# A change to a kernel

A Trainium2 kernel in raw Bass. Each change is traced through the code before it is run; then its result is given, and at the end why.

## The inputs

From the reference program:

~~~python
kernel_name = 'mk_xattn_ffn_d2_seqx_r8_8733a9'
~~~

The reference program's inputs, by name, type and shape:

~~~text
x: float32 [8, 128, 128]
ctx_1024: float32 [8, 128, 128]
L0_xattn_wqg: float32 [128]
L0_xattn_bqg: float32 [128]
L0_xattn_wkg: float32 [128]
L0_xattn_bkg: float32 [128]
L0_xattn_wvg: float32 [128]
L0_xattn_bvg: float32 [128]
L0_xattn_wql: float32 [128]
L0_xattn_bql: float32 [128]
L0_xattn_wkl: float32 [128]
L0_xattn_bkl: float32 [128]
L0_xattn_wvl: float32 [128]
L0_xattn_bvl: float32 [128]
L0_xattn_wp: float32 [128]
L0_xattn_bp: float32 [128]
L0_ffn_sim_matrix: float32 [128, 16]
L0_ffn_gates: float32 [16]
L0_ffn_q_proj: float32 [16, 128, 64]
L0_ffn_k_proj: float32 [16, 128, 64]
L0_ffn_v_proj: float32 [16, 128, 64]
L0_ffn_o_proj: float32 [16, 64, 128]
L1_xattn_Wk: float32 [128, 128]
L1_xattn_bk: float32 [128]
L1_xattn_Wq: float32 [128, 128]
L1_xattn_bq: float32 [128]
L1_xattn_Wc: float32 [128, 128]
L1_xattn_bc: float32 [128]
L1_ffn_Wg: float32 [128, 8]
L1_ffn_W1: float32 [8, 128, 176]
L1_ffn_W2: float32 [8, 128, 176]
L1_ffn_W3: float32 [8, 176, 128]
L1_ffn_Ws1: float32 [128, 352]
L1_ffn_Ws2: float32 [128, 352]
L1_ffn_Ws3: float32 [352, 128]
~~~

## The kernel

This version passes the check below. Parts that the changes do not touch are left out, as marked.

~~~python
from contextlib import ExitStack
import concourse.bass as bass
from concourse import mybir
F32 = mybir.dt.float32
F32R = mybir.dt.float32r
BF16 = mybir.dt.bfloat16
I32 = mybir.dt.int32
ALU = mybir.AluOpType
ACT = mybir.ActivationFunctionType
AX = mybir.AxisListType
NB = 8
T = 128
C = 128
H0, D0 = 4, 32
E0, HD = 16, 64
H1, D1 = 16, 8
E1, HID = 8, 176
HS = 2 * HID
HALF = NB // 2
EPS = 1e-5
NEG = -1e30
RUP = HS + E1 * HID
NSHARED = -(-HS // 128)
NROUTED = E1 * HID // 128
NCH = NSHARED + NROUTED
S0_SCALE = C ** -0.5
A_SCALE = HD ** -0.5
S1_SCALE = D1 ** -0.5
Q3 = 4 * NB + 2
F4 = Q3 + 4 * NB + 4
LAST = F4 + 2 * NCH + 3
WQG, BQG, WQL, BQL, WVG, BVG, WVL, BVL, WP = range(9)
R_BP, R_BC, R_BK, R_BQ = range(4)
def bc(ap, axis, n):
    a = ap.unsqueeze(axis)
    shape = list(a.shape)
    shape[axis] = n
    return a.to_broadcast(shape)
def diag(tile, start):
    a = tile.rearrange("p h c -> p (h c)")
    return bass.AP(a.tensor, a.offset + start, [list(a.ap[0]), [128 + D1, 8], [1, D1]])
def build(nc, x_d, ctx_d, ctxT_d, cols_d, rows_d, kv_d, wattn_d, wqkv_d, wo_d, wa_d, wb_d, wdn_d, wg_d, out_d):
    with ExitStack() as ctx:
        def sb(name, shape, dt=F32):
            return ctx.enter_context(nc.sbuf_tensor(name, shape, dt))
        def sem(name):
            return ctx.enter_context(nc.semaphore(name))
        xr = sb("xr", [T, NB, C])
        cx = sb("cx", [T, NB, C])
        cxT = sb("cxT", [C, NB * T])
# ... lines 51 to 55 left out
        kv = sb("kv", [C, 4, D0])
        wattn = sb("wattn", [C, 3, C])
        wqkv = sb("wqkv", [C, E0, 3 * HD])
        wo = sb("wo", [2 * HD, E0 // 2, C])
# ... lines 60 to 131 left out
        ry = sb("ry", [64, 2, T])
        yT = sb("yT", [C, 2, T])
        vT = exT[:, :, :].rearrange("p a n -> p (a n)").rearrange("p (v n) -> p v n", v=2)
        bd = ex[:, :, :].rearrange("p a n -> p (a n)").rearrange("p (v b n) -> p v b n", v=2, b=NB)
# ... lines 136 to 140 left out
        PB = [ctx.enter_context(nc.psum_tensor(f"bank{i}", [128, 512], F32)) for i in range(8)]
# ... lines 142 to 157 left out
        k1_used = sem("k1_used"); s_used = sem("s_used"); x1_ready = sem("x1_ready"); lg_used = sem("lg_used")
        x2_ready = sem("x2_ready"); kp_used = sem("kp_used"); x3_ready = sem("x3_ready"); xbc_ready = sem("xbc_ready")
        nmx_ready = sem("nmx_ready"); mixw_ready = sem("mixw_ready");
        k1_ready = sem("k1_ready"); sim2_ready = sem("sim2_ready"); simsum_ready = sem("simsum_ready")
        ssq_ready = sem("ssq_ready"); simr_ready = sem("simr_ready"); simn_ready = sem("simn_ready")
        egate_ready = sem("egate_ready"); vT_ready = sem("vT_ready")
        xn1_ready = sem("xn1_ready"); s_ready = sem("s_ready"); sc_ready = sem("sc_ready"); sce_ready = sem("sce_ready")
        bd_ready = sem("bd_ready"); att_ready = sem("att_ready")
        xn2_ready = sem("xn2_ready"); xn2T_ps = sem("xn2T_ps"); xn2T_ready = sem("xn2T_ready")
        lg_ps = sem("lg_ps"); gin_ready = sem("gin_ready"); gex_ready = sem("gex_ready")
        parts_ready = sem("parts_ready"); rwT_ps = sem("rwT_ps"); rwT_ready = sem("rwT_ready")
        rb_ready = sem("rb_ready"); hm_ready = sem("hm_ready"); qkv_done = sem("qkv_done")
        qk_ready = sem("qk_ready"); qkT_ps = sem("qkT_ps"); qkT_ready = sem("qkT_ready")
        s2_ps = sem("s2_ps"); s2_ready = sem("s2_ready"); p2_ready = sem("p2_ready"); pn_ready = sem("pn_ready")
        pT2_ps = sem("pT2_ps"); pT2_ready = sem("pT2_ready"); aT_ps = sem("aT_ps"); aT_ready = sem("aT_ready")
        mix_ready = sem("mix_ready"); o_ready = sem("o_ready")
        kp_ready = sem("kp_ready"); ksp_ready = sem("ksp_ready"); ksT_ps = sem("ksT_ps"); ks_ready = sem("ks_ready")
        xn3_ready = sem("xn3_ready"); xn3T_ps = sem("xn3T_ps"); xn3T_ready = sem("xn3T_ready")
        qp_ready = sem("qp_ready"); qsp_ready = sem("qsp_ready"); qsT_ps = sem("qsT_ps"); qs_ready = sem("qs_ready")
        km_ready = sem("km_ready"); vm_ready = sem("vm_ready")
        s3_ready = sem("s3_ready"); mx3_ready = sem("mx3_ready"); ex_ready = sem("ex_ready")
        exT_ps = sem("exT_ps"); exT_ready = sem("exT_ready"); pv_done = sem("pv_done")
        yT_ready = sem("yT_ready"); c_ready = sem("c_ready")
        xn4_ready = sem("xn4_ready"); xn4T_ps = sem("xn4T_ps"); xn4T_ready = sem("xn4T_ready")
        rt_ps = sem("rt_ps"); rt_used = sem("rt_used"); rin_ready = sem("rin_ready"); rex_ready = sem("rex_ready")
        wparts_ready = sem("wparts_ready"); wT_ps = sem("wT_ps"); wT_ready = sem("wT_ready")
        up_ready = sem("up_ready"); gated_ready = sem("gated_ready"); prod_ready = sem("prod_ready")
        hid_ready = sem("hid_ready"); down_done = sem("down_done");
        out_ready = sem("out_ready"); stored = sem("stored")
        def bs(hf):
            return slice(HALF * hf, HALF * hf + HALF)
        def head_rows(h):
            return slice(D0 * h, D0 * h + D0)
        def chunk_start(ch):
            return 128 * ch if ch < NSHARED else HS + 128 * (ch - NSHARED)
        def chunk_rows(ch):
            return chunk_start(ch + 1) - chunk_start(ch) if ch + 1 != NSHARED else HS - chunk_start(ch)
        def is_routed(k):
            return k % NCH >= NSHARED
        def n_routed(k):
            return NROUTED * (k // NCH) + max(k % NCH + 1 - NSHARED, 0)
        def routed_chunk(r):
            return (r - 1) // NROUTED * NCH + NSHARED + (r - 1) % NROUTED
        def tail(hf):
            return Q3 + 4 * (HALF * hf + HALF - 1) + (13 if hf else 15)
        def score_bank(u):
            return (0, 2, 7)[u % 3]
        def query_bank(b):
            return 7 if b < HALF else 6
        def pv_bank(b):
            return 4 if b % 2 == 0 else 5
        def router_bank(hf):
            return 5 if hf else 6
        def weights_in(hf):
            return tail(hf) + (6 if hf else 4)
        def b_read(eng, k):
            if is_routed(k):
                eng.wait_ge(prod_ready, n_routed(k))
            else:
                eng.wait_ge(hid_ready, k + 1)
        block = ctx.enter_context(nc.Block())
        @block.sync
        def _(sp):
            sp.dma_start(xr[:, bs(0), :], x_d[:, bs(0), :]).then_inc(ld_x[0], 16)
            sp.dma_start(colsim[:, :], cols_d).then_inc(ld_vec, 16)
            sp.dma_start(rowv[:, :], rows_d.partition_broadcast(128)).then_inc(ld_vec, 16)
            sp.dma_start(cx[:, bs(0), :], ctx_d[:, bs(0), :]).then_inc(ld_ctx[0], 16)
            sp.dma_start(xr[:, bs(1), :], x_d[:, bs(1), :]).then_inc(ld_x[1], 16)
            sp.dma_start(cx[:, bs(1), :], ctx_d[:, bs(1), :]).then_inc(ld_ctx[1], 16)
            sp.dma_start(cxT[:, :], ctxT_d).then_inc(ld_ctxT, 16)
            sp.dma_start(wqkv[:, :, :], wqkv_d).then_inc(ld_qkv, 16)
            sp.dma_start(wattn[:, :, :], wattn_d).then_inc(ld_attn, 16)
            sp.dma_start(wo[:, :, :], wo_d).then_inc(ld_o, 16)
            sp.dma_start(wa[:, :], wa_d).then_inc(ld_up, 16)
            sp.dma_start(wb[:, :], wb_d).then_inc(ld_up, 16)
            sp.dma_start(wg[:, :], wg_d).then_inc(ld_up, 16)
            short = NSHARED - 1
            sp.dma_start(wdn[:, 0:short, :], wdn_d[0:short * 128, :].rearrange("(k p) c -> p k c", p=128)).then_inc(ld_dn, 16)
            sp.dma_start(wdn[0:chunk_rows(short), short, :], wdn_d[short * 128:HS, :]).then_inc(ld_dn, 16)
            sp.dma_start(wdn[:, NSHARED:NCH, :], wdn_d[HS:RUP, :].rearrange("(k p) c -> p k c", p=128)).then_inc(ld_dn, 16)
            for hf in range(2):
                sp.wait_ge(out_ready, hf + 1)
                sp.dma_start(out_d[:, bs(hf), :], xr[:, bs(hf), :]).then_inc(stored, 16)
            sp.wait_ge(stored, 32)
        @block.gpsimd
        def _(pool):
            steps = [0]
            def link(ins):
                steps[0] += 1
                ins.then_inc(pool_step, 1)
                pool.wait_ge(pool_step, steps[0])
# ... lines 249 to 253 left out
            def power(dst, src, signal):
                nc.gpsimd.tensor_tensor(dst, src, m16[:, 0:src.shape[1]], ALU.pow).then_inc(signal, 1)
            def rstd_of(n, k, b0, b1):
                pool.wait_ge(ve_ready, n)
                power(rstd[:, k, b0:b1], ve[:, k, b0:b1], rstd_ready)
# ... lines 259 to 265 left out
            for hf in range(2):
                pool.wait_ge(xn1_ready, hf + 1)
                nc.gpsimd.tensor_tensor(xr[:, bs(hf), :], xr[:, bs(hf), :], bc(rows[:, R_BP, :], 1, HALF), ALU.add).then_inc(xbp_ready, 1)
            nc.gpsimd.memset(parts[:, :, :], 0.0).then_inc(zeroed, 1)
            for hf in range(2):
# ... lines 271 to 282 left out
            def fill_vm(b):
                if b >= 2:
                    pool.wait_ge(pv_done, 4 * (b - 1))
                for g in range(2):
                    ins = nc.gpsimd.tensor_copy(diag(vm[:, b % 2, 8 * g:8 * g + 8, :], 0),
                                                cx[:, b, 64 * g:64 * g + 64].rearrange("p (h i) -> p h i", i=D1))
                ins.then_inc(vm_ready, 1)
            def mask_k(b):
                pool.wait_ge(ks_ready, b + 1)
                if b >= 2:
                    pool.wait_ge(s3_ready, 4 * (b - 1))
                for g in range(4):
                    ins = nc.gpsimd.tensor_tensor(km[:, b % 2, g, :, :], bc(ks[:, b, g, :].bitcast(F32), 1, 4),
                                                  bc(hmask[:, :], 2, T), ALU.mult)
                ins.then_inc(km_ready, 1)
            def add_bc(b):
                pool.wait_ge(xn3_ready, b + 1)
                nc.gpsimd.tensor_tensor(xr[:, b, :], xr[:, b, :], rows[:, R_BC, :], ALU.add).then_inc(xbc_ready, 1)
            pool.wait_ge(ld_ctx[0], 16)
            pool.wait_ge(ld_ctx[1], 16)
# ... lines 303 to 318 left out
        def _(act):
# ... lines 320 to 342 left out
            def take_qkv(b):
                act.wait_ge(qkv_done, 4 * b + 4)
                if b >= 2:
                    act.wait_ge(aT_ps, b - 1)
                bank = PB[0 if b % 2 == 0 else 2]
                nc.scalar.activation(qk[:, b % 2, :], bank[:, 0:2 * HD], ACT.Copy)
                nc.scalar.activation(v2[:, b % 2, :, :], bc(bank[:, 2 * HD:3 * HD], 1, 2), ACT.Copy).then_inc(qk_ready, 1)
            def take_qkT(b):
                act.wait_ge(qkT_ps, b + 1)
                if b >= 2:
                    act.wait_ge(s2_ps, b - 1)
                nc.scalar.activation(qkT[:, b % 2, :, :].rearrange("p a t -> p (a t)"), PB[1][0:HD, 0:2 * T], ACT.Copy).then_inc(qkT_ready, 1)
            def exp2(b):
                act.wait_ge(s2_ready, b + 1)
                act.wait_ge(nmx_ready, b + 1)
                if b >= 2:
                    act.wait_ge(pT2_ps, b - 1)
                nc.scalar.activation(pn[:, b % 2, :], s2[:, b % 2, :], ACT.Exp, bias=nmx2[:, b:b + 1], scale=A_SCALE,
                                     accum_out=den2[:, b:b + 1]).then_inc(p2_ready, 1)
            def take_pT(b):
                act.wait_ge(pT2_ps, b + 1)
                if b >= 2:
                    act.wait_ge(aT_ps, b - 1)
                nc.scalar.activation(pT2[:, b % 2, :], PB[3][:, 0:T], ACT.Copy).then_inc(pT2_ready, 1)
            def take_aT(b):
                act.wait_ge(aT_ps, b + 1)
                if b >= 2:
                    act.wait_ge(mix_ready, 2 * (b - 1))
                nc.scalar.activation(aT[:, b % 2, :], PB[3][:, 0:T], ACT.Copy).then_inc(aT_ready, 1)
            def take_ks(b):
                act.wait_ge(ksT_ps, b + 1)
                nc.scalar.activation(ks[:, b, :, :].rearrange("p g t -> p (g t)"), PB[1][:, :], ACT.Copy).then_inc(ks_ready, 1)
            def take_xn3T(b):
                act.wait_ge(xn3T_ps, b + 1)
                if b >= 1:
                    act.wait_ge(qp_ready, b)
                nc.scalar.activation(xn3T[:, :], PB[query_bank(b)][:, 0:T], ACT.Copy).then_inc(xn3T_ready, 1)
            def take_qs(b):
                act.wait_ge(qsT_ps, b + 1)
                nc.scalar.activation(qs[:, b, :, :].rearrange("p g t -> p (g t)"), PB[query_bank(b)][:, :], ACT.Copy).then_inc(qs_ready, 1)
            def exp3(u):
                act.wait_ge(mx3_ready, u + 1)
                if u >= 4:
                    act.wait_ge(exT_ps, u - 3)
                for j in range(4):
                    last = nc.scalar.activation(ex[:, u % 4, T * j:T * j + T], PB[score_bank(u)][:, T * j:T * j + T],
                                                ACT.Exp, bias=mx3[:, u % 8, j:j + 1])
                last.then_inc(ex_ready, 1)
            def take_exT(v):
                act.wait_ge(exT_ps, v + 1)
                if v >= 4:
                    act.wait_ge(pv_done, v - 3)
                nc.scalar.activation(exT[:, v % 4, :], PB[1 if v % 2 == 0 else 3][:, :], ACT.Copy).then_inc(exT_ready, 1)
            def take_xn4T(hf):
                act.wait_ge(xn4T_ps, hf + 1)
                nc.scalar.activation(xn4T[:, 512 * hf:512 * hf + 512], PB[router_bank(hf)][:, :], ACT.Copy).then_inc(xn4T_ready, 1)
            def router_exp(hf):
                act.wait_ge(rin_ready, hf + 1)
                nc.scalar.activation(gex[:, 0:HALF, 0:E1], gin[:, 0:HALF, 0:E1], ACT.Exp).then_inc(rex_ready, 1)
            def take_wT(hf):
                act.wait_ge(wT_ps, hf + 1)
                nc.scalar.activation(wT[:, 512 * hf:512 * hf + 512], PB[router_bank(hf)][:, 0:256].bitcast(BF16), ACT.Copy).then_inc(wT_ready, 1)
            def silu(k):
                act.wait_ge(up_ready, k + 1)
                if k >= 2:
                    b_read(act, k - 2)
                n = chunk_rows(k % NCH)
                nc.scalar.activation(gated[0:n, k % 2, :], PB[0 if k % 2 == 0 else 2][0:n, :], ACT.Silu).then_inc(gated_ready, 1)
            for s in range(LAST):
                for b in range(NB):
# ... lines 413 to 426 left out
                    if s == 4 * b + 19:
                        take_qs(b)
                if 0 <= s - Q3 - 3 < 4 * NB:
                    take_exT(s - Q3 - 3)
                if 0 <= s - Q3 < 4 * NB:
                    exp3(s - Q3)
                for hf in range(2):
                    if s == tail(hf):
                        take_xn4T(hf)
                    if s == tail(hf) + 2:
                        router_exp(hf)
                    if s == weights_in(hf):
# ... lines 439 to 442 left out
        def _(dve):
            steps = [0]
            def link(ins):
                steps[0] += 1
                ins.then_inc(dve_step, 1)
                dve.wait_ge(dve_step, steps[0])
            V = nc.vector
            def stats(k, b0, b1):
                for b in range(b0, b1):
                    ins = V.bn_stats(st[:, k, b, :], xr[:, b, :])
                link(ins)
                for b in range(b0, b1):
                    ins = V.bn_aggr(mv[:, k, b, :], st[:, k, b, :])
                link(ins)
                V.tensor_scalar(ve[:, k, b0:b1], mv[:, k, b0:b1, 1], EPS, None, ALU.add).then_inc(ve_ready, 1)
            def normalise(dst, k, b0, b1, n, signal):
                dve.wait_ge(rstd_ready, n)
                for b in range(b0, b1):
                    ins = V.tensor_scalar(dst[:, b, :], xr[:, b, :], mv[:, k, b, 0:1], rstd[:, k, b:b + 1],
                                          ALU.subtract, ALU.mult)
                ins.then_inc(signal, 1)
            def first_of_max(f, l, vi, ti, e, n, w):
                link(V.tensor_reduce(gv[:, vi, 0:n], l, AX.X, ALU.max))
                link(V.tensor_tensor(ga[:, 0:n, 0:e], l, bc(gv[:, vi, 0:n], 2, e), ALU.is_equal))
                link(V.tensor_tensor(ga[:, 0:n, 0:e], ga[:, 0:n, 0:e], bc(w, 1, n), ALU.mult))
                link(V.tensor_reduce(gv[:, ti, 0:n], ga[:, 0:n, 0:e], AX.X, ALU.max))
                link(V.tensor_tensor(f, ga[:, 0:n, 0:e], bc(gv[:, ti, 0:n], 2, e), ALU.is_equal))
            def two_best(e, n):
                l, a, b = lg[:, 0:n, 0:e], f1[:, 0:n, 0:e], f2[:, 0:n, 0:e]
                w = order[:, E0 - e:E0]
                first_of_max(a, l, 0, 1, e, n, w)
                link(V.scalar_tensor_tensor(out=gin[:, 0:n, 0:e], in0=a, scalar=-1e30, in1=l, op0=ALU.mult, op1=ALU.add))
                first_of_max(b, gin[:, 0:n, 0:e], 2, 3, e, n, w)
                link(V.tensor_tensor(f1[:, 0:n, 0:e], a, b, ALU.add))
            def weigh(e, n, mask, into, b0):
                p = rw[:, 0:n, 0:e]
                link(V.tensor_tensor(p, gex[:, 0:n, 0:e], mask, ALU.mult))
                link(V.tensor_reduce(gv[:, 4, 0:n], p, AX.X, ALU.add))
                link(V.reciprocal(gv[:, 5, 0:n], gv[:, 4, 0:n]))
                link(V.tensor_tensor(p, p, bc(gv[:, 5, 0:n], 2, e), ALU.mult))
                for j in range(3):
                    part = into[:, b0:b0 + n, j * e:j * e + e]
                    ins = V.tensor_copy(part, p)
                    if j < 2:
                        link(ins)
                        link(V.tensor_tensor(p, p, part, ALU.subtract))
                return ins
            link(V.memset(ones[:, :], 1.0))
            c_ones_done = V.memset(wp2[:, :], 0.0)
# ... lines 492 to 496 left out
            dve.wait_ge(c_id, 1)
            V.tensor_reduce(part16[:, :], ident[:, 0:3 * E0].rearrange("p (m e) -> p e m", m=3), AX.X, ALU.add)
            V.tensor_reduce(part8[:, :], ident[:, 0:3 * E1].rearrange("p (m e) -> p e m", m=3), AX.X, ALU.add)
            V.tensor_reduce(hmask[:, :], ident[:, :].rearrange("p (g j i) -> p j g i", g=4, j=4), AX.XY, ALU.add).then_inc(c_part, 1)
            normalise(xna, 0, 0, HALF, 1, xn1_ready)
            normalise(xna, 0, HALF, NB, 2, xn1_ready)
# ... lines 503 to 518 left out
            for v in range(2):
                ins = V.tensor_tensor(kw[:, v, :, :], kw[:, v, :, :], bc(kb[:, v, :], 1, NB), ALU.add)
            link(ins)
            for v, q in enumerate((BQG, BQL)):
# ... lines 523 to 525 left out
            dve.wait_ge(egate_ready, 1)
            link(V.tensor_scalar(sgate[:, :], sgate[:, :], 1.0, None, ALU.add))
            V.reciprocal(sgate[:, :], sgate[:, :])
            def unit_sim():
                dve.wait_ge(simr_ready, 1)
                V.tensor_tensor(simn[:, :], sim, sim2[:, :], ALU.mult).then_inc(simn_ready, 1)
# ... lines 532 to 539 left out
            dve.wait_ge(s_used, 1)
            link(V.tensor_tensor(sc, sc, sc2, ALU.add))
            for v, q in enumerate((WQG, WQL)):
                ins = V.scalar_tensor_tensor(out=sc[:, v, :, :], in0=sc[:, v, :, :], scalar=cols[:, q:q + 1],
                                             in1=kw[:, v, :, :], op0=ALU.mult, op1=ALU.add)
            link(ins)
            w = sc.rearrange("p v b e -> p (v b) e")
# ... lines 547 to 550 left out
            dve.wait_ge(sce_ready, 1)
            link(V.tensor_reduce(cs[:, :], e, AX.X, ALU.add))
            link(V.reciprocal(cs[:, :], cs[:, :]))
            link(V.scalar_tensor_tensor(out=w, in0=e, scalar=wp2[:, 0:1], in1=bc(cs[:, :], 2, D0), op0=ALU.mult, op1=ALU.mult))
# ... lines 555 to 559 left out
            for hf in range(2):
                dve.wait_ge(att_ready, hf + 1)
                dve.wait_ge(xbp_ready, hf + 1)
                x = xr[:, bs(hf), :].rearrange("p b c -> p (b c)")
                V.tensor_tensor(x, x, PB[4 + hf][:, :], ALU.add).then_inc(x1_ready, 1)
                dve.wait_ge(x1_ready, hf + 1)
                stats(1, HALF * hf, HALF * hf + HALF)
# ... lines 567 to 587 left out
            def scale_hidden(i):
                b, q = i // 4, i % 4
                dve.wait_ge(rb_ready, i + 1)
                if i >= 8:
                    dve.wait_ge(qkv_done, i - 7)
                V.tensor_tensor(hm[:, b % 2, 4 * q:4 * q + 4, :], bc(xn2T[:, b, :], 1, 4),
                                PB[4 if i % 2 == 0 else 6][:, :].rearrange("p (e t) -> p e t", e=4), ALU.mult).then_inc(hm_ready, 1)
            def split(src, dst, hi, lo):
                s4 = bc(src[:, :].rearrange("p (g c) -> p g c", g=4), 2, 2)
                link(V.tensor_copy(dst[:, :, hi, :].bitcast(F32R), s4))
                return V.tensor_tensor(dst[:, :, lo, :], s4, dst[:, :, hi, :], ALU.subtract)
            def split_k(b):
                dve.wait_ge(kp_ready, b + 1)
                V.tensor_tensor(kf[:, :], PB[3][:, 0:C], rows[:, R_BK, :], ALU.add).then_inc(kp_used, 1)
                dve.wait_ge(kp_used, b + 1)
                if b >= 1:
                    dve.wait_ge(ksT_ps, b)
                split(kf, ksp, slice(0, 4, 2), slice(1, 4, 2)).then_inc(ksp_ready, 1)
            def split_q(b):
                dve.wait_ge(qp_ready, b + 1)
                if b >= 1:
                    dve.wait_ge(qsT_ps, b)
                link(V.scalar_tensor_tensor(out=qf[:, :], in0=PB[query_bank(b)][:, 0:C], scalar=S1_SCALE, in1=rows[:, R_BQ, :],
                                            op0=ALU.mult, op1=ALU.add))
                split(qf, qsp, slice(0, 2), slice(2, 4)).then_inc(qsp_ready, 1)
            def softmax2_max(b):
                dve.wait_ge(s2_ps, b + 1)
                V.tensor_tensor_reduce(s2[:, b % 2, :], PB[1][:, 0:T], causal[:, :], 1.0, NEG, ALU.add, ALU.max,
                                       mx2[:, b:b + 1]).then_inc(s2_ready, 1)
                dve.wait_ge(s2_ready, b + 1)
                V.tensor_scalar(nmx2[:, b:b + 1], mx2[:, b:b + 1], -A_SCALE, None, ALU.mult).then_inc(nmx_ready, 1)
            def softmax2_norm(b):
                dve.wait_ge(p2_ready, b + 1)
                link(V.reciprocal(rden2[:, b:b + 1], den2[:, b:b + 1]))
                V.tensor_scalar(pn[:, b % 2, :], pn[:, b % 2, :], rden2[:, b:b + 1], None, ALU.mult).then_inc(pn_ready, 1)
            def mix(b, i):
                dve.wait_ge(mixw_ready, 2 * b + i + 1)
                dve.wait_ge(aT_ready, b + 1)
                if b >= 1:
                    dve.wait_ge(o_ready, b)
                V.tensor_tensor(mixT[:, 4 * i:4 * i + 4, :], bc(aT[:, b % 2, :], 1, 4),
                                PB[5][:, :].rearrange("p (r t) -> p r t", r=4), ALU.mult).then_inc(mix_ready, 1)
            def after_mixture(b):
                dve.wait_ge(o_ready, b + 1)
                V.tensor_tensor(xr[:, b, :], xr[:, b, :], PB[5][:, 0:C], ALU.add).then_inc(x2_ready, 1)
                dve.wait_ge(x2_ready, b + 1)
                stats(2, b, b + 1)
            def softmax3(u):
                b, g = u // 4, u % 4
                bank = PB[score_bank(u)][:, :].rearrange("p (j k) -> p j k", j=4)
                dve.wait_ge(s3_ready, u + 1)
                V.tensor_reduce(mx3[:, u % 8, :], bank, AX.X, ALU.max, negate=True).then_inc(mx3_ready, 1)
            def divide(b):
                dve.wait_ge(pv_done, 4 * b + 4)
                bank = PB[pv_bank(b)][:, 0:2 * T]
                link(V.reciprocal(ry[:, :, :].rearrange("p g t -> p (g t)"), bank[64:128, :]))
                if b >= 2:
                    dve.wait_ge(c_ready, b - 1)
                for g in range(2):
                    ins = V.tensor_tensor(yT[64 * g:64 * g + 64, b % 2, :], ry[:, g, :], bank[0:64, T * g:T * g + T], ALU.mult)
                ins.then_inc(yT_ready, 1)
            def after_attention(b):
                dve.wait_ge(c_ready, b + 1)
                dve.wait_ge(xbc_ready, b + 1)
                V.tensor_tensor(xr[:, b, :], xr[:, b, :], PB[6][:, 0:C], ALU.add).then_inc(x3_ready, 1)
                dve.wait_ge(x3_ready, b + 1)
                stats(3, b, b + 1)
            def route(hf):
                dve.wait_ge(rt_ps, hf + 1)
                V.tensor_copy(lg[:, 0:HALF, 0:E1], PB[router_bank(hf)][:, 0:HALF * E1].rearrange("p (b e) -> p b e", e=E1)).then_inc(rt_used, 1)
                dve.wait_ge(rt_used, hf + 1)
                two_best(E1, HALF)
                V.tensor_tensor(gin[:, 0:HALF, 0:E1], lg[:, 0:HALF, 0:E1], bc(gv[:, 0, 0:HALF], 2, E1), ALU.subtract).then_inc(rin_ready, 1)
            def route_weights(hf):
                dve.wait_ge(zeroed, 3)
                dve.wait_ge(rex_ready, hf + 1)
                weigh(E1, HALF, f1[:, 0:HALF, 0:E1], wparts, HALF * hf).then_inc(wparts_ready, 1)
            def hidden(k):
                ch = k % NCH
                n = chunk_rows(ch)
                bank = PB[7 if k % 2 == 0 else 1][0:n, :]
                dve.wait_ge(gated_ready, k + 1)
                if k >= 3:
                    dve.wait_ge(down_done, k - 2)
                if not is_routed(k):
                    V.tensor_tensor(hid[0:n, k % 3, :], gated[0:n, k % 2, :], bank, ALU.mult).then_inc(hid_ready, 1)
                    return
                if k >= 2:
                    dve.wait_ge(hid_ready, k - 1)
                V.tensor_tensor(prod[:, k % 2, :], gated[:, k % 2, :], bank, ALU.mult).then_inc(prod_ready, 1)
                dve.wait_ge(prod_ready, n_routed(k))
                V.tensor_tensor(hid[:, k % 3, :], prod[:, k % 2, :], PB[3 if n_routed(k) % 2 == 1 else 4][:, :], ALU.mult).then_inc(hid_ready, 1)
            def result(hf):
                dve.wait_ge(down_done, NCH * (hf + 1))
                x = xr[:, bs(hf), :].rearrange("p b c -> p (b c)")
                V.tensor_tensor(x, x, PB[5 if hf else 6][:, :], ALU.add).then_inc(out_ready, 1)
            scale_hidden(0)
            scale_hidden(1)
            dve.wait_ge(c_pool, 3)
            for s in range(LAST):
                for b in range(NB):
                    if s == 4 * b + 7:
                        softmax2_max(b)
                    if s == 4 * b + 8:
                        softmax2_norm(b)
                    if s == 4 * b + 11:
                        mix(b, 0)
                    if s == 4 * b + 12:
                        mix(b, 1)
                    if s == 4 * b + 14:
                        after_mixture(b)
                    if s == 4 * b + 15:
                        normalise(xna, 2, b, b + 1, 5 + b, xn3_ready)
                    if s == 4 * b + 18:
                        split_q(b)
                    if s == 4 * b + 4:
                        split_k(b)
                if s + 2 < 4 * NB:
                    scale_hidden(s + 2)
                if 0 <= s - Q3 < 4 * NB:
                    softmax3(s - Q3)
                for b in range(NB):
                    if s == Q3 + 4 * b + 8:
                        divide(b)
                    if s == Q3 + 4 * b + 10:
                        after_attention(b)
                    if s == Q3 + 4 * b + 12:
                        normalise(xnb, 3, b, b + 1, 5 + NB + b, xn4_ready)
                for hf in range(2):
                    if s == tail(hf) + 2:
                        route(hf)
                    if s == tail(hf) + 3:
                        route_weights(hf)
                if 0 <= s - F4 < 2 * NCH:
                    hidden(s - F4)
                if s - F4 in (NCH + 2, 2 * NCH + 2):
                    result(0 if s - F4 == NCH + 2 else 1)
        @block.tensor
        def _(pe):
            mm = nc.tensor.matmul
            tr = nc.tensor.transpose
            pe.wait_ge(c_ones, 1)
            for hf in range(2):
                pe.wait_ge(xn1_ready, hf + 1)
                pe.wait_ge(ld_ctx[hf], 16)
                for b in range(HALF * hf, HALF * hf + HALF):
                    for h in range(H0):
                        r = head_rows(h)
                        mm(PB[0][r, D0 * b:D0 * b + D0], xna[:, b, r], cx[:, b, r], start=True, stop=True)
                        last = mm(PB[0][r, NB * D0 + b:NB * D0 + b + 1], xna[:, b, r], ones[:, 0:1], start=True, stop=True)
                last.then_inc(s_ready, 1)
                if hf == 0:
                    pe.wait_ge(ld_ctx[1], 16)
                    for b in range(NB):
                        for h in range(H0):
                            r = head_rows(h)
                            last = mm(PB[2][r, D0 * b:D0 * b + D0], ones[:, 0:D0], cx[:, b, r], start=True, stop=True)
                    last.then_inc(k1_ready, 1)
            pe.wait_ge(sim2_ready, 1)
            mm(PB[3][:, 0:E0], ones[:, :], sim2[:, :], start=True, stop=True).then_inc(simsum_ready, 1)
            pe.wait_ge(vT_ready, 2)
            pe.wait_ge(bd_ready, 1)
            for hf in range(2):
                for i in range(HALF):
                    b = HALF * hf + i
                    for v in range(2):
                        last = mm(PB[4 + hf][:, C * i:C * i + C], vT[:, v, T * b:T * b + T], bd[:, v, b, :],
                                  start=(v == 0), stop=(v == 1))
                last.then_inc(att_ready, 1)
# ... lines 757 to 762 left out
            for hf in range(2):
                pe.wait_ge(xn2T_ready, hf + 1)
                for b in range(HALF * hf, HALF * hf + HALF):
                    last = mm(PB[1][:, E0 * b:E0 * b + E0], xn2T[:, b, :], simn[:, :], start=True, stop=True)
            last.then_inc(lg_ps, 1)
            pe.wait_ge(c_sel, 1)
# ... lines 769 to 773 left out
            def spread(i):
# ... lines 775 to 782 left out
                for e in range(4):
                    last = mm(PB[4 if i % 2 == 0 else 6][:, T * e:T * e + T], sel[:, 4 * q + e, :], rwT[:, b, :],
                              start=True, stop=True)
                last.then_inc(rb_ready, 1)
            def project(i):
                b, q = i // 4, i % 4
                bank = PB[0 if b % 2 == 0 else 2]
                pe.wait_ge(hm_ready, i + 1)
                if i == 0:
                    pe.wait_ge(ld_qkv, 16)
                    pe.wait_ge(s_used, 1)
                if i == 4:
                    pe.wait_ge(rwT_ready, 1)
                if q == 0 and b >= 2:
                    pe.wait_ge(qk_ready, b - 1)
                for e in range(4 * q, 4 * q + 4):
                    last = mm(bank[:, 0:3 * HD], hm[:, b % 2, e, :], wqkv[:, e, :], start=(e == 0), stop=(e == E0 - 1))
                last.then_inc(qkv_done, 1)
            def turn_qk(b):
                pe.wait_ge(ks_ready, b) if b >= 1 else pe.wait_ge(lg_used, 1)
                pe.wait_ge(qk_ready, b + 1)
                tr(PB[1][0:HD, 0:T], qk[:, b % 2, 0:HD], ident[:, :])
                tr(PB[1][0:HD, T:2 * T], qk[:, b % 2, HD:2 * HD], ident[:, :]).then_inc(qkT_ps, 1)
            def scores2(b):
                pe.wait_ge(qkT_ready, b + 1)
                mm(PB[1][:, 0:T], qkT[:, b % 2, 0, :], qkT[:, b % 2, 1, :], start=True, stop=True).then_inc(s2_ps, 1)
            def turn_p(b):
                pe.wait_ge(kp_used, b + 2) if b + 1 < NB else pe.wait_ge(aT_ready, b)
                pe.wait_ge(pn_ready, b + 1)
                tr(PB[3][:, 0:T], pn[:, b % 2, :], ident[:, :]).then_inc(pT2_ps, 1)
            def attend2(b):
                pe.wait_ge(pT2_ready, b + 1)
                mm(PB[3][:, 0:T], v2[:, b % 2, :, :].rearrange("p j d -> p (j d)"), pT2[:, b % 2, :], start=True, stop=True).then_inc(aT_ps, 1)
            def project_k(b):
                if b == 0:
                    pe.wait_ge(ld_attn, 16)
                    pe.wait_ge(rwT_ready, 2)
                if b == 1:
                    pe.wait_ge(kp_used, 1)
                if b >= 2:
                    pe.wait_ge(aT_ready, b - 1)
                mm(PB[3][:, 0:C], cxT[:, T * b:T * b + T], wattn[:, 0, :], start=True, stop=True).then_inc(kp_ready, 1)
            def turn_k(b):
                pe.wait_ge(s2_ready, b + 1)
                pe.wait_ge(ksp_ready, b + 1)
                for g in range(4):
                    last = tr(PB[1][:, T * g:T * g + T], ksp[:, g, :, :].rearrange("p a c -> p (a c)"), ident[:, :])
                last.then_inc(ksT_ps, 1)
            def spread_pairs(b, i):
                if i == 0:
                    pe.wait_ge(c_sel, 2)
                    pe.wait_ge(x2_ready, b) if b >= 1 else pe.wait_ge(x1_ready, 2)
                if i == 1:
                    pe.wait_ge(mix_ready, 2 * b + 1)
                for r in range(4):
                    last = mm(PB[5][:, T * r:T * r + T], sel2[:, 4 * i + r, :, :].rearrange("p j d -> p (j d)"), rwT[:, b, :],
                              start=True, stop=True)
                last.then_inc(mixw_ready, 1)
            def project_o(b):
                if b == 0:
                    pe.wait_ge(ld_o, 16)
                pe.wait_ge(mix_ready, 2 * b + 2)
                for r in range(E0 // 2):
                    last = mm(PB[5][:, 0:C], mixT[:, r, :], wo[:, r, :], start=(r == 0), stop=(r == E0 // 2 - 1))
                last.then_inc(o_ready, 1)
            def turn_x3(b):
                if b == 0:
                    pe.wait_ge(xn2T_ready, 2)
                elif b == HALF:
                    pe.wait_ge(hm_ready, 4 * NB)
                else:
                    pe.wait_ge(qs_ready, b)
                if b == NB - 1:
                    pe.wait_ge(x3_ready, 1)
                pe.wait_ge(xn3_ready, b + 1)
                tr(PB[query_bank(b)][:, 0:T], xna[:, b, :], ident[:, :]).then_inc(xn3T_ps, 1)
            def project_q(b):
                pe.wait_ge(xn3T_ready, b + 1)
                mm(PB[query_bank(b)][:, 0:C], xn3T[:, :], wattn[:, 1, :], start=True, stop=True).then_inc(qp_ready, 1)
            def turn_q(b):
                pe.wait_ge(qsp_ready, b + 1)
                for g in range(4):
                    last = tr(PB[query_bank(b)][:, T * g:T * g + T], qsp[:, g, :, :].rearrange("p a c -> p (a c)"), ident[:, :])
                last.then_inc(qsT_ps, 1)
            def scores3(u):
                b, g = u // 4, u % 4
                bank = score_bank(u)
                if u >= 3:
                    pe.wait_ge(ex_ready, u - 2)
                elif bank == 7:
                    pe.wait_ge(qs_ready, HALF)
                else:
                    pe.wait_ge(qk_ready, NB - 1 + u)
                pe.wait_ge(km_ready, b + 1)
                pe.wait_ge(qs_ready, b + 1)
                mm(PB[bank][:, :], qs[:, b, g, :], km[:, b % 2, g, :, :].rearrange("p j k -> p (j k)"),
                   start=True, stop=True).then_inc(s3_ready, 1)
            def turn_ex(v):
                if v == 0:
                    pe.wait_ge(ks_ready, NB)
                elif v == 1:
                    pe.wait_ge(aT_ready, NB)
                else:
                    pe.wait_ge(exT_ready, v - 1)
                pe.wait_ge(ex_ready, v + 1)
                for j in range(4):
                    last = tr(PB[1 if v % 2 == 0 else 3][:, T * j:T * j + T], ex[:, v % 4, T * j:T * j + T], ident[:, :])
                last.then_inc(exT_ps, 1)
            def attend3(w):
                b, g = w // 4, w % 4
                pe.wait_ge(exT_ready, w + 1)
                if g == 0:
                    pe.wait_ge(vm_ready, b + 1)
                    if b == 0:
                        pe.wait_ge(hm_ready, 4 * NB)
                    elif b == 1:
                        pe.wait_ge(x2_ready, NB)
                    else:
                        pe.wait_ge(yT_ready, b - 1)
                for j in range(4):
                    h = 4 * g + j
                    last = mm(PB[pv_bank(b)][:, T * (g // 2):T * (g // 2) + T], vm[:, b % 2, h, :], exT[:, w % 4, T * j:T * j + T],
                              start=(h % 8 == 0), stop=(h % 8 == 7))
                last.then_inc(pv_done, 1)
            def project_c(b):
                if b <= 1:
                    pe.wait_ge(qs_ready, NB - 1 + b)
                if b >= 1:
                    pe.wait_ge(x3_ready, b)
                if b == HALF + 1:
                    pe.wait_ge(rt_used, 1)
                if b == HALF + 2:
                    pe.wait_ge(wT_ready, 1)
                pe.wait_ge(yT_ready, b + 1)
                mm(PB[6][:, 0:C], yT[:, b % 2, :], wattn[:, 2, :], start=True, stop=True).then_inc(c_ready, 1)
            def turn_x4(hf):
                pe.wait_ge(yT_ready, NB) if hf else pe.wait_ge(x3_ready, HALF + 1)
                pe.wait_ge(xn4_ready, HALF * hf + HALF)
                for i in range(HALF):
                    last = tr(PB[router_bank(hf)][:, T * i:T * i + T], xnb[:, HALF * hf + i, :], ident[:, :])
                last.then_inc(xn4T_ps, 1)
            def router(hf):
                pe.wait_ge(xn4T_ready, hf + 1)
                if hf == 0:
                    pe.wait_ge(ld_up, 48)
                for i in range(HALF):
                    b = HALF * hf + i
                    last = mm(PB[router_bank(hf)][:, E1 * i:E1 * i + E1], xn4T[:, T * b:T * b + T], wg[:, :], start=True, stop=True)
                last.then_inc(rt_ps, 1)
            def turn_w(hf):
                pe.wait_ge(rt_used, 2) if hf else pe.wait_ge(x3_ready, HALF + 2)
                pe.wait_ge(wparts_ready, hf + 1)
                for i in range(HALF):
                    last = tr(PB[router_bank(hf)][:, 0:256].bitcast(BF16)[:, T * i:T * i + T], wparts[:, HALF * hf + i, :], identb[:, :])
                last.then_inc(wT_ps, 1)
            def up(k):
                hf, ch = k // NCH, k % NCH
                n = chunk_rows(ch)
                c0 = chunk_start(ch)
                x = xn4T[:, 512 * hf:512 * hf + 512]
                if k < 2:
                    pe.wait_ge(ex_ready, 4 * NB)
                    if k == 1:
                        pe.wait_ge(exT_ready, 4 * NB)
                else:
                    pe.wait_ge(gated_ready, k - 1)
                    b_read(pe, k - 2)
                pe.wait_ge(xn4T_ready, hf + 1)
                mm(PB[0 if k % 2 == 0 else 2][0:n, :], wa[:, c0:c0 + n], x, start=True, stop=True)
                last = mm(PB[7 if k % 2 == 0 else 1][0:n, :], wb[:, c0:c0 + n], x, start=True, stop=True)
                if is_routed(k):
                    r = n_routed(k)
                    if r == 2:
                        pe.wait_ge(yT_ready, NB)
                    if r >= 3:
                        pe.wait_ge(hid_ready, routed_chunk(r - 2) + 1)
                    pe.wait_ge(wT_ready, hf + 1)
                    last = mm(PB[3 if r % 2 == 1 else 4][:, :], selw[:, :, :].rearrange("p e j -> p (e j)")[:, c0 - HS:c0 - HS + 128],
                              wT[:, 512 * hf:512 * hf + 512], start=True, stop=True)
                last.then_inc(up_ready, 1)
            def down(k):
                hf, ch = k // NCH, k % NCH
                n = chunk_rows(ch)
                pe.wait_ge(hid_ready, k + 1)
                if ch == 0:
                    pe.wait_ge(wT_ready, 2) if hf else pe.wait_ge(x3_ready, NB)
                    pe.wait_ge(ld_dn, 48)
                for i in range(HALF):
                    last = mm(PB[5 if hf else 6][:, C * i:C * i + C], hid[0:n, k % 3, T * i:T * i + T], wdn[0:n, ch, :],
                              start=(ch == 0 and i == 0), stop=(ch == NCH - 1), skip_group_check=True)
                last.then_inc(down_done, 1)
            spread(0)
            spread(1)
            for s in range(LAST):
                for b in range(NB):
                    if s == 4 * b + 5:
                        turn_qk(b)
                    if s == 4 * b + 6:
                        scores2(b)
                    if s == 4 * b + 8:
                        turn_k(b)
                    if s == 4 * b + 9:
                        turn_p(b)
                    if s == 4 * b + 10:
                        attend2(b)
                    if s == 4 * b + 11:
                        spread_pairs(b, 0)
                    if s == 4 * b + 12:
                        spread_pairs(b, 1)
                    if s == 4 * b + 13:
                        project_o(b)
                    if s == 4 * b + 16:
                        turn_x3(b)
                    if s == 4 * b + 17:
                        project_q(b)
                    if s == 4 * b + 19:
                        turn_q(b)
                    if s == 4 * b + 3:
                        project_k(b)
                if s + 2 < 4 * NB:
                    spread(s + 2)
                if s < 4 * NB:
                    project(s)
                for b in range(NB):
                    if s == Q3 + 4 * b + 9:
                        project_c(b)
                for hf in range(2):
                    if s == tail(hf):
                        turn_x4(hf)
                    if s == tail(hf) + 1:
                        router(hf)
                    if s == weights_in(hf):
                        turn_w(hf)
                if 0 <= s - Q3 + 1 < 4 * NB:
                    scores3(s - Q3 + 1)
                if 0 <= s - Q3 - 3 < 4 * NB:
                    turn_ex(s - Q3 - 3)
                if 0 <= s - Q3 - 4 < 4 * NB:
                    attend3(s - Q3 - 4)
                if 0 <= s - F4 < 2 * NCH:
                    up(s - F4)
                if 0 <= s - F4 - 2 < 2 * NCH:
                    down(s - F4 - 2)
def kernel(**inputs):
    import numpy as np
    import concourse.bacc as bacc
    from concourse.bass_utils import run_bass_kernel_spmd
    a = {k: np.asarray(v) for k, v in inputs.items()}
    xa, fa, xb, fb = "L0_xattn_", "L0_ffn_", "L1_xattn_", "L1_ffn_"
    ctx = a["ctx_1024"]
    kvecs = np.stack([a[xa + n] for n in ("wkg", "bkg", "wkl", "bkl")])
    laid = {
        "x": a["x"].transpose(1, 0, 2),
        "ctx": ctx.transpose(1, 0, 2),
        "ctxT": ctx.reshape(NB * T, C).T,
        "cols": np.stack([a[xa + n] for n in ("wqg", "bqg", "wql", "bql", "wvg", "bvg", "wvl", "bvl", "wp")] + list(a[fa + "sim_matrix"].T), axis=1),
        "rows": np.concatenate([a[xa + "bp"], a[xb + "bc"], a[xb + "bk"], a[xb + "bq"], a[fa + "gates"]]),
        "kv": kvecs.reshape(4, H0, D0).transpose(1, 0, 2).reshape(H0, 4 * D0),
        "wattn": np.stack([a[xb + n].T for n in ("Wk", "Wq", "Wc")], axis=1),
        "wqkv": np.concatenate([a[fa + n] for n in ("q_proj", "k_proj", "v_proj")], axis=2).transpose(1, 0, 2),
        "wo": a[fa + "o_proj"].reshape(E0 // 2, 2 * HD, C).transpose(1, 0, 2),
        "wa": np.concatenate([a[fb + "Ws1"], a[fb + "W1"].transpose(1, 0, 2).reshape(C, E1 * HID)], axis=1),
        "wb": np.concatenate([a[fb + "Ws2"], a[fb + "W2"].transpose(1, 0, 2).reshape(C, E1 * HID)], axis=1),
        "wdn": np.concatenate([a[fb + "Ws3"], a[fb + "W3"].reshape(E1 * HID, C)], axis=0),
# ... lines 1047 to 1050 left out
    for name, v in laid.items():
        v = np.ascontiguousarray(v)
        arrays[f"{name}_dram"] = v
        args.append(nc.dram_tensor(f"{name}_dram", v.shape, mybir.dt.from_np(v.dtype), kind="ExternalInput").ap())
    out = nc.dram_tensor("out_dram", (T, NB, C), F32, kind="ExternalOutput").ap()
    build(nc, *args, out)
    r = run_bass_kernel_spmd(nc, [arrays], core_ids=[0])
    return np.ascontiguousarray(r.results[0]["out_dram"].transpose(1, 0, 2))
~~~

## The check

Each version is built for the chip and then run in the instruction-level simulator with its race detector on. The run must end, and the outputs must be finite and agree with the reference within bounds. A version can fail by a data race, a semaphore race, a deadlock, NaN or inf, wrong values, a read of memory that it has not written, or a refusal by the build. The simulator fills memory that was never written with NaN and refuses most reads of bytes that still belong to an earlier tile. The race detector takes semaphore waits and drains, with what follows from them, as order. Queue order serves between TensorE's matmuls and transposes, except in the row-tile case below; on another engine it does not order a compute instruction's write after an earlier compute instruction's read, whatever the distance. It also counts as data races, when nothing orders them, two engines on one PSUM bank and 32-partition quadrant, reads included; two matmuls from different row tiles of one tiling mode into one bank and quadrant; and two Pool instructions in which different Q7 cores both read or both write the same 16 partitions, the cores being counted from each operand's start partition. A wait on an engine's compute instruction covers its earlier compute instructions. Most reads of SBUF or PSUM bytes last written under another tensor's name are refused, padding included.

## Change 1, to the kernel above

~~~diff
--- before.py
+++ after.py
@@ -199,13 +199,15 @@
         def routed_chunk(r):
             return (r - 1) // NROUTED * NCH + NSHARED + (r - 1) % NROUTED
         def tail(hf):
-            return Q3 + 4 * (HALF * hf + HALF - 1) + (13 if hf else 15)
+            return Q3 + 4 * (HALF * hf + HALF - 1) + (14 if hf else 16)
         def score_bank(u):
             return (0, 2, 7)[u % 3]
         def query_bank(b):
             return 7 if b < HALF else 6
         def pv_bank(b):
             return 4 if b % 2 == 0 else 5
+        def c_bank(b):
+            return 6 if b < NB - 1 else 4
         def router_bank(hf):
             return 5 if hf else 6
         def weights_in(hf):
@@ -649,7 +651,7 @@
             def after_attention(b):
                 dve.wait_ge(c_ready, b + 1)
                 dve.wait_ge(xbc_ready, b + 1)
-                V.tensor_tensor(xr[:, b, :], xr[:, b, :], PB[6][:, 0:C], ALU.add).then_inc(x3_ready, 1)
+                V.tensor_tensor(xr[:, b, :], xr[:, b, :], PB[c_bank(b)][:, 0:C], ALU.add).then_inc(x3_ready, 1)
                 dve.wait_ge(x3_ready, b + 1)
                 stats(3, b, b + 1)
             def route(hf):
@@ -709,12 +711,12 @@
                 for b in range(NB):
                     if s == Q3 + 4 * b + 8:
                         divide(b)
-                    if s == Q3 + 4 * b + 10:
+                    if s == Q3 + 4 * b + 11:
                         after_attention(b)
-                    if s == Q3 + 4 * b + 12:
+                    if s == Q3 + 4 * b + 13:
                         normalise(xnb, 3, b, b + 1, 5 + NB + b, xn4_ready)
                 for hf in range(2):
-                    if s == tail(hf) + 2:
+                    if s == tail(hf) + 1:
                         route(hf)
                     if s == tail(hf) + 3:
                         route_weights(hf)
@@ -907,14 +909,14 @@
             def project_c(b):
                 if b <= 1:
                     pe.wait_ge(qs_ready, NB - 1 + b)
-                if b >= 1:
+                if 1 <= b < NB - 1:
                     pe.wait_ge(x3_ready, b)
                 if b == HALF + 1:
                     pe.wait_ge(rt_used, 1)
                 if b == HALF + 2:
                     pe.wait_ge(wT_ready, 1)
                 pe.wait_ge(yT_ready, b + 1)
-                mm(PB[6][:, 0:C], yT[:, b % 2, :], wattn[:, 2, :], start=True, stop=True).then_inc(c_ready, 1)
+                mm(PB[c_bank(b)][:, 0:C], yT[:, b % 2, :], wattn[:, 2, :], start=True, stop=True).then_inc(c_ready, 1)
             def turn_x4(hf):
                 pe.wait_ge(yT_ready, NB) if hf else pe.wait_ge(x3_ready, HALF + 1)
                 pe.wait_ge(xn4_ready, HALF * hf + HALF)
@@ -953,7 +955,7 @@
                 if is_routed(k):
                     r = n_routed(k)
                     if r == 2:
-                        pe.wait_ge(yT_ready, NB)
+                        pe.wait_ge(x3_ready, NB)
                     if r >= 3:
                         pe.wait_ge(hid_ready, routed_chunk(r - 2) + 1)
                     pe.wait_ge(wT_ready, hf + 1)
@@ -965,7 +967,7 @@
                 n = chunk_rows(ch)
                 pe.wait_ge(hid_ready, k + 1)
                 if ch == 0:
-                    pe.wait_ge(wT_ready, 2) if hf else pe.wait_ge(x3_ready, NB)
+                    pe.wait_ge(wT_ready, 2) if hf else pe.wait_ge(x3_ready, NB - 1)
                     pe.wait_ge(ld_dn, 48)
                 for i in range(HALF):
                     last = mm(PB[5 if hf else 6][:, C * i:C * i + C], hid[0:n, k % 3, T * i:T * i + T], wdn[0:n, ch, :],
@@ -1004,7 +1006,7 @@
                 if s < 4 * NB:
                     project(s)
                 for b in range(NB):
-                    if s == Q3 + 4 * b + 9:
+                    if s == Q3 + 4 * b + 10:
                         project_c(b)
                 for hf in range(2):
                     if s == tail(hf):
~~~

### Trace

1. Hunks in diff order.
   - `tail(hf)`: offsets 15/13 become 16/14. New `c_bank(b)`: bank 6 for b<7, bank 4 for b=7.
   - `after_attention`: reads `PB[c_bank(b)]`, signals `x3_ready`.
   - DVE loop: `after_attention` moves from +10 to +11, the `xnb` normalise from +12 to +13, `route` from tail+2 to tail+1.
   - `project_c`: the `x3_ready` wait now holds for 1<=b<7; the output goes to `PB[c_bank(b)]`, signalling `c_ready`.
   - `up`: at r==2 the wait becomes `x3_ready` >= 8 instead of `yT_ready` >= 8 (bank 4).
   - `down`: for hf 0 the wait becomes `x3_ready` >= 7 (bank 6).
   - PE loop: `project_c` moves from Q3+4b+9 to Q3+4b+10.

2. Constants. Q3 = 4*8+2 = 34. HS = 352, so NSHARED = 3; NROUTED = 8*176/128 = 11; NCH = 14. F4 = 34+32+4 = 70; LAST = 70+28+3 = 101. New tail(0) = 34+12+16 = 62 and tail(1) = 34+28+14 = 76; weights_in gives 66 and 82.

3. `c_bank` and bank 4. Could `project_c(7)` overwrite bank 4 while `divide(6)` still reads it? `pv_bank(6)` is 4 and `pv_bank(7)` is 5. `project_c(7)` keeps `pe.wait_ge(yT_ready, b + 1)`, that is 8, raised by `divide(7)`. That follows `divide(6)` on DVE, and a wait on an engine's compute instruction covers its earlier compute ones. The overwrite is ordered, and both sides name the same bank through `c_bank(b)`. The operand is a [128,128] fp32 output in one bank, which is legal for a matmul.

4. Bank 4 against the routed chunks. r=1 is k=3 (bank 3) and r=2 is k=4 (bank 4), with `up(4)` at s=74. It waits `x3_ready` >= 8, raised by `after_attention(7)`, the reader of bank 4, at DVE s = 34+28+11 = 73. Could this wait close a cycle? `after_attention(7)` comes before `hidden(3)` in step 73 and needs `c_ready` 8 from `project_c(7)` at PE s=72. Of the `hidden` calls, only `hidden(0..2)` stand ahead of it, fed by `up(0..2)` at s=70..72. No cycle arises there.

5. Bank 6 against `down(0)` at s=72. It accumulates in bank 6 after `x3_ready` >= 7, whose seventh increment is `after_attention(6)`, the last c-read of bank 6. `project_c(7)` no longer touches that bank, so its dropped `x3_ready` wait leaves no bank-6 reader exposed.

6. Router in bank 6. `turn_x4(0)` is at s=62 and waits `x3_ready` >= 5; `project_c(4)` is at s=60 and `after_attention(4)` at DVE s=61. `xn4_ready` >= 4 comes from the normalise of b=3 at s = 34+12+13 = 59. `router(0)` is at s=63, `route(0)` at DVE s=63. `project_c(5)` at s=64 waits `rt_used` >= 1 and writes after that read. `turn_w(0)` at s=66 waits `x3_ready` >= 6, from DVE s=65, and `wparts_ready` from the same step. `project_c(6)` at s=68 waits `wT_ready` >= 1, signalled by `take_wT(0)` in ACT step 66. For hf 1, `turn_x4` at s=76 needs `xn4_ready` 8, from DVE s = 34+28+13 = 75; `route(1)` at DVE s=77 pairs with `router(1)` at PE s=77. The late half is consistent.

7. The first trip of the moved `project_c`. `project_c(0)` is now at s = 34+0+10 = 44; before it was at 43. Bank 6 is at this time also the query bank for b>=4. What does PE issue at s=44? The first `for b in range(NB)` body has `if s == 4 * b + 16: turn_x3(b)`; for b=7 that is 28+16 = 44. The `project_c` loop stands after that body, after `spread` and after `project`. So in step 44 `turn_x3(7)` comes first and `project_c(0)` second.

8. What does `turn_x3(7)` wait for? For b=7 the first branch gives `pe.wait_ge(qs_ready, 7)`; then `if b == NB - 1: pe.wait_ge(x3_ready, 1)`. That second wait protects bank 6: `after_attention(0)` must have read `project_c(0)`'s output before the transpose lands in it. Who raises `x3_ready` to 1? The printed increment is in `after_attention(b)`, after `dve.wait_ge(c_ready, b + 1)`, which for b=0 is `c_ready` >= 1. The printed increment of `c_ready` is the matmul in `project_c`, whose first trip is `project_c(0)`.

9. Is there another way round? Waits on PE stand in its own instruction stream, so PE cannot issue `project_c(0)` until the earlier wait passes. Before the change, `project_c(0)` stood in step 43, one step ahead of `turn_x3(7)`; its `qs_ready` >= 7 is met through `turn_q(6)` at PE s = 24+19 = 43, in the earlier loop of that step. `after_attention(0)` then sat at DVE s=44 and could run. Now the matmul is behind the wait on its own consumer. DVE reaches s = 34+11 = 45 and halts on `c_ready` >= 1, if an earlier wait has not halted it. `x3_ready` remains 0.

10. Could unseen lines supply the increment? The omitted parts of kernel, `spread` and `weigh` are not printed. The counts in the visible uses (`x3_ready` >= b, >= NB) match exactly one increment per `after_attention`, eight in all, and `c_ready` likewise one per `project_c`. An extra early increment would break those waits, so the printed lines settle the cycle.

11. Weighing. The bank 4 and bank 6 handovers near the end are ordered, but execution does not reach them. The circular order is PE at `x3_ready` >= 1, DVE at `c_ready` >= 1, and `project_c(0)` queued behind the PE wait. It holds on every schedule, and no race ahead of it was found in the changed lines. The forecast is a deadlock at step 44.

Verdict before the run: it deadlocks (chance of passing: 3 in 100).

### Result

The version deadlocked.

~~~text
DeadlockException: Deadlock detected!
simulate(): machine quiescent with 7 timeline(s) still parked — deadlock:
  Core 0: DVE waits for PE, PE waits for DVE.
  Core 0: DVE is stuck at I-1442 (TensorReduce, kernel.py:641): s3_ready (Sem186) is 11 and must be >= 12. PE I-2894 (Matmult, kernel.py:880) would add 1, but comes 5 instructions after I-2886, where PE is stuck; 20 more instructions would add to it.
  Core 0: PE is stuck at I-2886 (EventSemaphore, just before kernel.py:860): x3_ready (Sem130) is 0 and must be >= 1. DVE I-1445 (TensorTensor, kernel.py:654) would add 1, but comes 2 instructions after I-1442, where DVE is stuck; 7 more instructions would add to it.
  Core 0: SP is stuck at I-69 (DMACopy, kernel.py:242): out_ready (Sem209) is 0 and must be >= 1. DVE I-1795 (TensorTensor, kernel.py:685) would add 1, but comes 190 instructions after I-1442, where DVE is stuck; 1 more instruction would add to it.
  Core 0: ACT is stuck at I-512 (EventSemaphore, just before kernel.py:381): xn3T_ps (Sem178) is 7 and must be >= 8. PE I-2887 (Matmult, kernel.py:860) would add 1, but comes 1 instruction after I-2886, where PE is stuck.
  Core 0: PL is stuck at I-180 (TensorTensor, kernel.py:257): ve_ready (Sem119) is 12 and must be >= 13. DVE I-1451 (TensorScalarPtr, kernel.py:459) would add 1, but comes 5 instructions after I-1442, where DVE is stuck; 7 more instructions would add to it.
~~~

## Trying a fix

Steps 7 to 9 found it: PE at line 860 holds x3_ready 0 of 1 ahead of `project_c(0)`. DVE stops at s3_ready 11 of 12, before `after_attention(0)`; scores3(11) is queued behind PE's wait. Restoring both b=0 steps, 43 and 44, is necessary; moving the matmul alone leaves that loop.

~~~diff
--- before.py
+++ after.py
@@ -712,5 +712,5 @@
                     if s == Q3 + 4 * b + 8:
                         divide(b)
-                    if s == Q3 + 4 * b + 11:
+                    if s == Q3 + 4 * b + (11 if b else 10):
                         after_attention(b)
                     if s == Q3 + 4 * b + 13:
@@ -1007,5 +1007,5 @@
                     project(s)
                 for b in range(NB):
-                    if s == Q3 + 4 * b + 10:
+                    if s == Q3 + 4 * b + (10 if b else 9):
                         project_c(b)
                 for hf in range(2):
~~~

`project_c(0)` again precedes `turn_x3(7)`, and `after_attention(0)` follows softmax3(10), which needs only scores3(10) from PE step 43. Bank 6 is read before the transpose. For b=1 the later place is safe, since `qs_ready` reaches 8 at step 47. The remaining risk is the Pool order in left-out lines and the late bank 4 and router handovers, now reached for the first time; the recount finds them ordered. Chance of passing: 90 in 100.

The patched version passed the check.

The pass confirms that restoring both b = 0 positions breaks the cycle, and in the simulator the late handovers run clean; the patched version was not run on a chip. It cures the fault and gives up the later place for b = 0 only. The cause's "is necessary" is too strong: with `c_bank(0)` outside bank 6 and that bank's reuse ordered, the wait in `turn_x3(7)` could go.

## Why change 1 failed

The deciding rule, from the code and the message, is that an engine parked at a wait issues nothing behind it. In the passing kernel the matmul stood one PE step ahead of the transpose, and its reader on DVE came before `softmax3(11)`. A chip would hang too (not run): the Trainium skill's page on debugging hangs names unsatisfiable semaphore waits as a cause.

The trace in hindsight. Steps 7 to 9 found a real cycle, which was enough for the verdict.

Step 11 is false in "DVE at `c_ready` >= 1": DVE parks earlier in step 45, in `softmax3(11)`. Step 9 made the stop conditional on no earlier wait, but never tested `softmax3(11)`, so the cycle through `scores3(11)` was missed. The difference matters for the repair: moving only `project_c(0)` back would leave that cycle in place.

Step 10 argued about left-out lines from counts; the message settles that, since the semaphore still stood at 0. It also listed `weigh` among the parts not printed, which is false: `weigh` is printed in full. The failing run never reached the later handovers of steps 3 to 6; the patched version ran through them and passed.

To carry over. When a producer or its reader moves by a loop step, find every wait on its semaphore and compare positions inside the step on both engines, including the other waits, such as `softmax3`, that stand ahead of the moved call.
